# A change to a kernel

A Trainium2 kernel in Tile for eight cores. Each change is traced through the code before it is run; then its result is given, and at the end why.

## The inputs

From the reference program:

~~~python
kernel_name = 'mk_adaln_d1_jaxref_r8_ed7e6e'
~~~

The reference program's inputs, by name, type and shape, before any split over the cores:

~~~text
L0_attn_x: bfloat16 [16, 512, 128]
L0_attn_norm_g: bfloat16 [128]
L0_attn_norm_b: bfloat16 [128]
L0_attn_f_Win: bfloat16 [512, 128]
L0_attn_f_convw: bfloat16 [256, 1, 4]
L0_attn_f_convb: bfloat16 [256]
L0_attn_f_Wx: bfloat16 [40, 256]
L0_attn_f_Wdt: bfloat16 [256, 8]
L0_attn_f_bdt: bfloat16 [256]
L0_attn_f_Alog: bfloat16 [256, 16]
L0_attn_f_D: bfloat16 [256]
L0_attn_f_Wout: bfloat16 [128, 256]
L0_attn_b_Win: bfloat16 [512, 128]
L0_attn_b_convw: bfloat16 [256, 1, 4]
L0_attn_b_convb: bfloat16 [256]
L0_attn_b_Wx: bfloat16 [40, 256]
L0_attn_b_Wdt: bfloat16 [256, 8]
L0_attn_b_bdt: bfloat16 [256]
L0_attn_b_Alog: bfloat16 [256, 16]
L0_attn_b_D: bfloat16 [256]
L0_attn_b_Wout: bfloat16 [128, 256]
L0_ffn_gate_w: bfloat16 [128, 8]
L0_ffn_ew1: bfloat16 [8, 128, 256]
L0_ffn_ew2: bfloat16 [8, 128, 256]
L0_ffn_ew3: bfloat16 [8, 256, 128]
L0_ffn_sw1: bfloat16 [128, 256]
L0_ffn_sw2: bfloat16 [128, 256]
L0_ffn_sw3: bfloat16 [256, 128]
L0_c: bfloat16 [16, 128]
L0_wmod: bfloat16 [128, 768]
~~~

## The kernel

This version passes the check below.

~~~python
import concourse.bass as bass
import concourse.tile as tile
from concourse import mybir
F32 = mybir.dt.float32
BF = mybir.dt.bfloat16
ALU = mybir.AluOpType
ACT = mybir.ActivationFunctionType
ET = mybir.EngineType
PSUM = bass.MemoryType.PSUM
SH = ("core_a", "core_b", "hbm")
DIRS = ("f", "b")
LA = 12
NH = 3
def input_shard_spec():
    return {"L0_attn_x": (SH, None, None), "L0_c": (SH, None)}
def kernel(tc, ins, outs):
    with (
        tc.tile_pool(name="cst", bufs=1) as cst,
        tc.tile_pool(name="wk", bufs=2) as wk,
        tc.tile_pool(name="pb", bufs=3, space=PSUM) as pbp,
        tc.tile_pool(name="py", bufs=2, space=PSUM) as pyp,
        tc.tile_pool(name="pa", bufs=1, space=PSUM) as pap,
        tc.tile_pool(name="pm", bufs=2, space=PSUM) as pmp,
        tc.tile_pool(name="dr", bufs=1, space=bass.MemoryType.DRAM) as drp,
        tc.manual_schedule(engines={ET.Activation, ET.DVE, ET.Pool, ET.PE}),
    ):
        body(tc, ins, outs, cst, wk, pbp, pyp, pap, pmp, drp)
def body(tc, ins, outs, cst, wk, pbp, pyp, pap, pmp, drp):
    nc = tc.nc
    out = outs[0]
    nd = ins["L0_attn_x"]
    V, S, P, PE = nc.vector, nc.scalar, nc.gpsimd, nc.tensor
    def pm(dtype=F32, n=512):
        return pmp.tile([128, n], dtype, name="pm", tag="pm")
    def pb_(dtype=F32, n=512):
        return pbp.tile([128, n], dtype, name="pb", tag="pb")
    xs = [cst.tile([128, 4, 128], BF, name=f"xs{b}") for b in range(2)]
    def load_x(eng, b):
        eng.dma_start(xs[b][:].rearrange("p (c j) d -> p c j d", c=2), nd[b].rearrange("(c p j) d -> p c j d", c=2, p=128))
    cT = cst.tile([128, 2], BF, name="cT")
    nc.sync.dma_start(cT[:], ins["L0_c"][:, :].rearrange("b k -> k b"))
    load_x(nc.sync, 0)
    wmod = cst.tile([128, 768], BF, name="wmod")
    S.dma_start(wmod[:], ins["L0_wmod"][:, :])
    W = {}
    def load_w(eng, z):
        p = f"L0_attn_{z}_"
        w = W[z] = {}
        w["Win"] = cst.tile([128, 4, 128], BF, name=f"Win{z}")
        eng.dma_start(w["Win"][:], ins[p + "Win"][:, :].rearrange("(c e) d -> e c d", e=128))
        sm = w["sm"] = cst.tile([128, 2, 23], BF, name=f"sm{z}")
        eng.dma_start(sm[:, :, 0:4], ins[p + "convw"][:, :, :].rearrange("(h p) o j -> p h (o j)", p=128))
        eng.dma_start(sm[:, :, 4:5], ins[p + "convb"][:].rearrange("(h p o) -> p h o", p=128, o=1))
        w["Wx"] = cst.tile([40, 256], BF, name=f"Wx{z}")
        eng.dma_start(w["Wx"][:], ins[p + "Wx"][:, :])
        w["Wdt"] = cst.tile([128, 2, 8], BF, name=f"Wdt{z}")
        eng.dma_start(w["Wdt"][:], ins[p + "Wdt"][:, :].rearrange("(h p) r -> p h r", p=128))
        eng.dma_start(sm[:, :, 5:6], ins[p + "bdt"][:].rearrange("(h p o) -> p h o", p=128, o=1))
        eng.dma_start(sm[:, :, 6:7], ins[p + "D"][:].rearrange("(h p o) -> p h o", p=128, o=1))
        eng.dma_start(sm[:, :, 7:23], ins[p + "Alog"][:, :].rearrange("(h p) n -> p h n", p=128))
    ngb = cst.tile([128, 2], BF, name="ngb")
    load_w(nc.sync, "f")
    P.dma_start(ngb[:, 0:1], ins["L0_attn_norm_g"][:].rearrange("(p o) -> p o", o=1))
    P.dma_start(ngb[:, 1:2], ins["L0_attn_norm_b"][:].rearrange("(p o) -> p o", o=1))
    load_w(nc.sync, "b")
    load_x(nc.sync, 1)
    ones = cst.tile([128, 4], BF, name="ones")
    V.memset(ones[:], 1.0)
    one32 = cst.tile([128, 1], F32, name="one32")
    V.memset(one32[:], 1.0)
    idb = cst.tile([128, 128], BF, name="idb")
    idf = cst.tile([128, 128], F32, name="idf")
    def diag(o, i, n):
        P.affine_select(
            out=o, in_=i.unsqueeze(2).to_broadcast([128, n, 128]), pattern=[[0, n], [-1, 128]],
            base=0, channel_multiplier=1, compare_op=ALU.is_equal, fill=0.0)
    diag(idb[:].unsqueeze(1), ones[:, 0:1], 1)
    mhalf = cst.tile([128, 8], F32, name="mhalf")
    V.memset(mhalf[:], -0.5)
    ngf = cst.tile([128, 2], F32, name="ngf")
    xnT = [cst.tile([128, 518], BF, name=f"xnT{b}") for b in range(2)]
    for b in range(2):
        P.memset(xnT[b][:, 0:3], 0.0)
        P.memset(xnT[b][:, 515:518], 0.0)
    one_r = cst.tile([1, 128], BF, name="one_r")
    V.memset(one_r[:], 1.0)
    inc_r = cst.tile([1, 384], BF, name="inc_r")
    V.memset(inc_r[:], 0.0)
    V.memset(inc_r[:, 128:256], 1.0)
    sc = cst.tile([128, 2], F32, name="sc")
    S.activation(sc[:], mhalf[:, 0:2], ACT.Silu)
    S.activation(sc[:], cT[:], ACT.Silu)
    s2 = cst.tile([128, 2, 2], BF, name="s2")
    scb = [cst.tile([128, 2, 128], BF, name=f"scb{b}") for b in range(2)]
    mod = cst.tile([128, 2, 768], F32, name="mod")
    def mod_s():
        V.tensor_copy(s2[:, 0], sc[:])
        V.tensor_tensor(out=s2[:, 1], in0=sc[:], in1=s2[:, 0], op=ALU.subtract)
        for b in range(2):
            V.tensor_copy(scb[b][:], s2[:, :, b].unsqueeze(2).to_broadcast([128, 2, 128]))
    def mod_mm(b, q, pool=pm):
        ps = pool()
        PE.matmul(ps[:, 0:384], lhsT=one_r[:], rhs=inc_r[:], start=True, stop=False)
        for i in range(2):
            PE.matmul(ps[:, 0:384], lhsT=scb[b][:, i, :], rhs=wmod[:, q * 384:(q + 1) * 384], start=False, stop=(i == 1))
        S.activation(mod[:, b, q * 384:(q + 1) * 384], ps[:, 0:384], ACT.Copy)
    def M(b, i):
        return mod[:, b, i * 128:(i + 1) * 128]
    def bc4(b, i):
        return M(b, i).unsqueeze(1).to_broadcast([128, 4, 128])
    def gates():
        g = mod[:].rearrange("p b (i d) -> p b i d", i=6)[:, :, 2::3, :]
        sg = wk.tile([128, 2, 2, 128], F32, name="sg", tag="h2", bufs=1)
        ng = wk.tile([128, 2, 2, 128], F32, name="ng", tag="o1", bufs=1)
        V.tensor_scalar(out=sg[:], in0=g, scalar1=0.0, scalar2=2.0, op0=ALU.is_ge, op1=ALU.mult)
        V.tensor_scalar(out=ng[:], in0=g, scalar1=-1.0, scalar2=0.25, op0=ALU.mult, op1=ALU.max)
        V.tensor_tensor(out=ng[:], in0=ng[:], in1=g, op=ALU.max)
        V.scalar_tensor_tensor(out=g, in0=sg[:], scalar=-1.0, in1=ng[:], op0=ALU.add, op1=ALU.mult)
    def stats(src):
        st = wk.tile([128, 4, 6], F32, name="st")
        mv = wk.tile([128, 4, 2], F32, name="mv")
        rs = wk.tile([128, 4], F32, name="rs")
        for j in range(4):
            V.bn_stats(out=st[:, j, :], in_=src[:, j, :])
        for j in range(4):
            V.bn_aggr(out=mv[:, j, :], in_=st[:, j, :])
        V.tensor_scalar_add(rs[:], mv[:, :, 1], 1e-5)
        P.tensor_tensor(out=rs[:], in0=rs[:], in1=mhalf[:, 0:4], op=ALU.pow)
        return mv, rs
    def apply(dst, src, b, isc, ish, mv, rs):
        for j in range(4):
            V.scalar_tensor_tensor(out=dst[:, j, :], in0=src[:, j, :], scalar=mv[:, j, 0:1], in1=M(b, isc), op0=ALU.subtract, op1=ALU.mult)
        for j in range(4):
            V.scalar_tensor_tensor(out=dst[:, j, :], in0=dst[:, j, :], scalar=rs[:, j:j + 1], in1=M(b, ish), op0=ALU.mult, op1=ALU.add)
    xg = [cst.tile([128, 4, 128], F32, name=f"xg{b}") for b in range(2)]
    hs = {}
    sts = {}
    def norm1s(b):
        sts[b] = stats(xs[b])
    def norm1a(b):
        h = hs[b] = wk.tile([128, 4, 128], F32, name="h")
        apply(h, xs[b], b, 1, 0, *sts[b])
        sts[b] = stats(h)
    def norm2a(b):
        h = hs[b]
        xh = wk.tile([128, 4, 128], BF, name="xh", bufs=1)
        mv, rs = sts[b]
        for j in range(4):
            V.tensor_scalar(out=xh[:, j, :], in0=h[:, j, :], scalar1=mv[:, j, 0:1], scalar2=rs[:, j:j + 1], op0=ALU.subtract, op1=ALU.mult)
        sts[b, 0] = xh
    def norm2t(b):
        ps = sts[b, 1] = pm(BF)
        for j in range(4):
            PE.transpose(ps[:, j * 128:(j + 1) * 128], sts[b, 0][:, j, :], idb[:])
    def norm2b(b):
        S.activation(
            xnT[b][:, 3:515].rearrange("d (c p j) -> d c j p", c=2, j=2),
            sts[b, 1][:].rearrange("d (c j p) -> d c j p", c=2, j=2), ACT.Identity, scale=ngf[:, 0:1], bias=ngf[:, 1:2])
    def norm_x(b):
        V.tensor_tensor(out=xg[b][:], in0=hs[b][:], in1=bc4(b, 2), op=ALU.mult)
        V.tensor_tensor(out=xg[b][:], in0=xg[b][:], in1=xs[b][:], op=ALU.add)
    def prep_s(z):
        smf = W[z]["smf"] = cst.tile([128, 2, 23], F32, name=f"smf{z}")
        V.tensor_copy(smf[:, :, 0:5], W[z]["sm"][:, :, 0:5])
    def prep_s2(z):
        V.tensor_copy(W[z]["smf"][:, :, 5:23], W[z]["sm"][:, :, 5:23])
    def prep_d(z):
        w = W[z]
        for hf in range(2):
            dw = w["dw", hf] = wk.tile([128, 4, 128], BF, name="dw")
            diag(dw[:], w["smf"][:, hf, 0:4], 4)
    def prep_w(z):
        w = W[z]
        WT = w["WT"] = cst.tile([128, 2, 4, 128], BF, name=f"WT{z}")
        for hf in range(2):
            ps = pb_()
            for j in range(4):
                PE.matmul(ps[:, j * 128:(j + 1) * 128], lhsT=w["Win"][:, hf, :], rhs=w["dw", hf][:, j, :], start=True, stop=True)
            S.activation(WT[:, hf], ps[:].rearrange("p (j e) -> p j e", j=4), ACT.Copy)
    def prep_x(z):
        w = W[z]
        ps = pm(BF)
        for hf in range(2):
            PE.transpose(ps[:, hf * 40:(hf + 1) * 40], w["Wx"][:, hf * 128:(hf + 1) * 128], idb[0:40, 0:40])
        for hf in range(2):
            PE.transpose(ps[0:8, 128 + hf * 128:256 + hf * 128], w["Wdt"][:, hf, :], idb[:])
        WxT = w["WxT"] = cst.tile([128, 2, 40], BF, name=f"WxT{z}")
        WdT = w["WdT"] = cst.tile([8, 256], BF, name=f"WdT{z}")
        S.activation(WxT[:].rearrange("p h r -> p (h r)"), ps[:, 0:80], ACT.Copy)
        S.activation(WdT[:], ps[0:8, 128:384], ACT.Copy)
        ps = pm(BF)
        for hf in range(2):
            PE.transpose(ps[:, hf * 128:(hf + 1) * 128], w["Win"][:, 2 + hf, :], idb[:])
        WzT = w["WzT"] = cst.tile([128, 256], BF, name=f"WzT{z}")
        S.activation(WzT[:], ps[:, 0:256], ACT.Copy)
    def prep_D(z):
        dD = W[z]["dD"] = cst.tile([128, 2, 128], BF, name=f"dD{z}")
        diag(dD[:], W[z]["smf"][:, :, 6], 2)
    def prep_wout(z):
        w = W[z]
        Wout = cst.tile([128, 256], BF, name=f"Wout{z}")
        nc.sync.dma_start(Wout[:], ins[f"L0_attn_{z}_Wout"][:, :])
        ps = pm(BF)
        for hf in range(2):
            PE.transpose(ps[:, hf * 128:(hf + 1) * 128], Wout[:, hf * 128:(hf + 1) * 128], idb[:])
        WoT = cst.tile([128, 256], BF, name=f"WoT{z}")
        S.activation(WoT[:], ps[:, 0:256], ACT.Copy)
        w["WoG"] = [cst.tile([128, 2, 128], BF, name=f"WoG{z}{b}") for b in range(2)]
        for b in range(2):
            P.tensor_tensor(out=w["WoG"][b][:], in0=WoT[:].rearrange("p (h d) -> p h d", h=2),
                            in1=M(b, 2).unsqueeze(1).to_broadcast([128, 2, 128]), op=ALU.mult)
    u = [[cst.tile([128, 2, 512], BF, name=f"u{b}{zi}") for zi in range(2)] for b in range(2)]
    zs = [[cst.tile([128, 2, 512], BF, name=f"zs{b}{zi}") for zi in range(2)] for b in range(2)]
    def in_u(b, zi, hf, pool=pm):
        w = W[DIRS[zi]]
        ps = pool()
        for j in range(4):
            s = j if zi == 0 else 6 - j
            PE.matmul(ps[:], lhsT=w["WT"][:, hf, j, :], rhs=xnT[b][:, s:s + 512], start=(j == 0), stop=(j == 3))
        S.activation(u[b][zi][:, hf], ps[:], ACT.Silu, bias=w["smf"][:, hf, 4:5])
    def in_z(b, zi, hf, pool=pm):
        w = W[DIRS[zi]]
        ps = pool()
        PE.matmul(ps[:], lhsT=w["WzT"][:, hf * 128:(hf + 1) * 128], rhs=xnT[b][:, 3:515], start=True, stop=True)
        S.activation(zs[b][zi][:, hf], ps[:], ACT.Silu)
    dts = {}
    Bg = {}
    Cg = {}
    Cbt = {}
    xds = {}
    A = [cst.tile([128, 2, 16], F32, name=f"A{zi}") for zi in range(2)]
    cdr = drp.tile([2, 2, 16, 512], BF, name="cdr")
    def xproj(b, zi):
        w = W[DIRS[zi]]
        uu = u[b][zi]
        ps = pm()
        for hf in range(2):
            PE.matmul(ps[0:40, :], lhsT=w["WxT"][:, hf, :], rhs=uu[:, hf, :], start=(hf == 0), stop=(hf == 1))
        xds[b, zi, 1] = ps
        ps = xds[b, zi, 2] = pm()
        for tt in range(4):
            for hf in range(2):
                PE.matmul(ps[:, tt * 32:(tt + 1) * 32], lhsT=uu[:, hf, tt * 128:(tt + 1) * 128],
                          rhs=w["WxT"][:, hf, 8:40], start=(hf == 0), stop=(hf == 1))
    def xproj_e(b, zi):
        xd = xds[b, zi] = wk.tile([40, 512], BF, name="xd")
        V.tensor_copy(xd[:], xds[b, zi, 1][0:40, :])
        nc.sync.dma_start(cdr[zi, b], xd[24:40, :])
        ps = xds[b, zi, 2]
        pv = ps[:, 0:128].rearrange("p (t n) -> p t n", t=4)
        bg = Bg[b, zi] = wk.tile([128, 4, 4, 4], BF, name="Bg")
        V.tensor_copy(bg[:].rearrange("p g t n -> p t g n"), pv[:, :, 0:16].rearrange("p t (g n) -> p t g n", g=4))
        cg = Cg[b, zi] = wk.tile([128, 4, 4], BF, name="Cg")
        V.tensor_copy(cg[:], pv[:, :, 16::4])
    def load_C(b, zi, g):
        Cb = Cbt[b, zi, g] = cst.tile([128, 3, 512], BF, name="Cb", tag="Cb", bufs=5)
        nc.sync.dma_start(Cb[:], cdr[zi, b, 4 * g + 1:4 * g + 4].unsqueeze(0).to_broadcast([128, 3, 512]))
    def dtproj(b, zi, hf):
        w = W[DIRS[zi]]
        if hf == 0:
            dts[b, zi] = cst.tile([128, 2, 512], F32, name="dt", tag="dt", bufs=3)
        ps = pm()
        PE.matmul(ps[:], lhsT=w["WdT"][:, hf * 128:(hf + 1) * 128], rhs=xds[b, zi][0:8, :], start=True, stop=True)
        S.activation(dts[b, zi][:, hf], ps[:], ACT.Softplus, bias=w["smf"][:, hf, 5:6])
    dgt = {}
    dgc = {}
    duT = {}
    pys = {}
    a_t = {}
    b_t = {}
    hh_t = {}
    units = [(0, 0, 0), (0, 0, 1), (0, 1, 0), (0, 1, 1), (1, 0, 0), (1, 0, 1), (1, 1, 0), (1, 1, 1)]
    zdr = drp.tile([5, 128, 128, 16], BF, name="zdr")
    def zero_diag():
        zt = cst.tile([128, 128, 16], BF, name="dgt", tag="dgt", bufs=6)
        V.memset(zt[:], 0.0)
        for g in range(5):
            nc.sync.dma_start(zdr[g], zt[:])
    def diag_bc(b, zi, g):
        t = cst.tile([128, 128, 16], BF, name="dgt", tag="dgt", bufs=6)
        src = (Bg[b, zi][:, g] if g < 4 else Cg[b, zi][:]).rearrange("p t n -> p (t n)")
        if (b, zi) == (0, 0):
            tv = t[:].rearrange("p e r -> p (e r)").rearrange("p (r e) -> p r e", r=16)
            diag(tv, src, 16)
            dgt[b, zi, g] = lambda tt, q, tv=tv: tv[:, tt * 4 + q, :]
        else:
            dgt[b, zi, g] = lambda tt, q, t=t: t[:, :, tt * 4 + q]
            base = zdr[g]
            dd = bass.AP(tensor=base.tensor, offset=base.offset, ap=[[129 * 16, 128], [1, 16]])
            nc.sync.dma_start(dd, src)
            nc.sync.dma_start(t[:], zdr[g])
    def prep_unit(ui):
        b, zi, hf = units[ui]
        du = duT[ui, 0] = wk.tile([128, 512], BF, name="du", bufs=1)
        V.tensor_tensor(out=du[:], in0=dts[b, zi][:, hf], in1=u[b][zi][:, hf], op=ALU.mult)
    def prep_unit_t(ui):
        du = duT[ui, 0]
        ps = pm(BF)
        for tt in range(4):
            PE.transpose(ps[:, tt * 128:(tt + 1) * 128], du[:, tt * 128:(tt + 1) * 128], idb[:])
        duT[ui] = wk.tile([128, 512], BF, name="duT")
        S.activation(duT[ui][:], ps[:], ACT.Copy)
    def emit_a(k):
        ui, n = divmod(k, 16)
        b, zi, hf = units[ui]
        a_t[k] = cst.tile([128, 512], BF, name="a", tag="a", bufs=14)
        S.activation(a_t[k][:], dts[b, zi][:, hf], ACT.Exp, scale=A[zi][:, hf, n:n + 1])
    def loc(k):
        ui, n = divmod(k, 16)
        return (ui, n, *units[ui], *divmod(n, 4))
    def pb_mm(k):
        ui, n, b, zi, hf, g, q = loc(k)
        pb = b_t[k] = pb_()
        for tt in range(4):
            PE.matmul(pb[:, tt * 128:(tt + 1) * 128], lhsT=duT[ui][:, tt * 128:(tt + 1) * 128], rhs=dgt[b, zi, g](tt, q), start=True, stop=True)
    def scan(k):
        ui, n, b, zi, hf, g, q = loc(k)
        if q == 0:
            hh_t[ui, g, 0] = wk.tile([128, 512], BF, name="hq")
            dst = hh_t[ui, g, 0][:]
        else:
            if q == 1:
                hh_t[ui, g] = wk.tile([128, 3, 512], BF, name="hh", bufs=NH)
            dst = hh_t[ui, g][:, q - 1, :]
        a, pb = a_t[k], b_t[k]
        if zi == 0:
            V.tensor_tensor_scan(out=dst, data0=a[:], data1=pb[:], initial=0.0, op0=ALU.mult, op1=ALU.add)
        else:
            V.tensor_tensor_scan(out=dst[:, ::-1], data0=a[:, ::-1], data1=pb[:, ::-1], initial=0.0, op0=ALU.mult, op1=ALU.add)
    def c_trans(k):
        ui, n, b, zi, hf, g, q = loc(k)
        if n == 0:
            pys[ui] = pyp.tile([128, 512], F32, name="py")
            PE.matmul(pys[ui][:], lhsT=W[DIRS[zi]]["dD"][:, hf, :], rhs=u[b][zi][:, hf], start=True, stop=False, skip_group_check=True)
        ps = pm(BF)
        for tt in range(4):
            PE.transpose(ps[:, tt * 128:(tt + 1) * 128], hh_t[ui, g, 0][:, tt * 128:(tt + 1) * 128], idb[:])
        hqT = hh_t[ui, g, 1] = wk.tile([128, 512], BF, name="hqT")
        S.activation(hqT[:], ps[:], ACT.Copy)
    def c_mm(k):
        ui, n, b, zi, hf, g, q = loc(k)
        hqT = hh_t[ui, g, 1]
        for tt in range(4):
            PE.matmul(pys[ui][:, tt * 128:(tt + 1) * 128], lhsT=hqT[:, tt * 128:(tt + 1) * 128], rhs=dgt[b, zi, 4](tt, g), start=False, stop=False, skip_group_check=True)
    def h_c(k):
        ui, n, b, zi, hf, g, q = loc(k)
        hc = hh_t[ui, g, 2] = wk.tile([128, 3, 512], BF, name="hc")
        eng = V if k == 127 else P
        eng.tensor_tensor(out=hc[:], in0=hh_t[ui, g][:], in1=Cbt[b, zi, g][:], op=ALU.mult)
    def n_sum(k):
        ui, n, b, zi, hf, g, q = loc(k)
        for i in range(3):
            PE.matmul(pys[ui][:], lhsT=idb[:], rhs=hh_t[ui, g, 2][:, i, :], start=False, stop=(g == 3 and i == 2), skip_group_check=True)
    def fin_unit(ui):
        b, zi, hf = units[ui]
        V.tensor_tensor(out=zs[b][zi][:, hf], in0=zs[b][zi][:, hf], in1=pys[ui][:], op=ALU.mult)
    x1 = [cst.tile([128, 4, 128], F32, name=f"x1{b}") for b in range(2)]
    acc_bf = [cst.tile([128, 4, 128], BF, name=f"acc{b}") for b in range(2)]
    hT = cst.tile([128, 512], BF, name="hT")
    lT = cst.tile([128, 512], BF, name="lT")
    wg = cst.tile([128, 4, 8], F32, name="wg")
    xsT = cst.tile([128, 8, 512], BF, name="xsT")
    gw = cst.tile([128, 8], BF, name="gw")
    w1 = cst.tile([128, 9, 256], BF, name="w1")
    w2 = cst.tile([128, 9, 256], BF, name="w2")
    w3 = cst.tile([128, 9, 2, 128], BF, name="w3")
    h2s = {}
    ex = {}
    def load_moe():
        e = nc.sync
        e.dma_start(gw[:], ins["L0_ffn_gate_w"][:, :])
        e.dma_start(w1[:, 8, :], ins["L0_ffn_sw1"][:, :])
        e.dma_start(w2[:, 8, :], ins["L0_ffn_sw2"][:, :])
        e.dma_start(w3[:, 8, :, :], ins["L0_ffn_sw3"][:, :].rearrange("(k h) d -> h k d", h=128))
        e.dma_start(w1[:, 0:8, :], ins["L0_ffn_ew1"][:, :, :].rearrange("e d h -> d e h"))
        e.dma_start(w2[:, 0:8, :], ins["L0_ffn_ew2"][:, :, :].rearrange("e d h -> d e h"))
        for kk in range(2):
            e.dma_start(w3[:, 0:8, kk, :], ins["L0_ffn_ew3"][:, kk * 128:(kk + 1) * 128, :].rearrange("e h d -> h e d"))
    def outproj(b):
        ps = pm()
        for j in range(4):
            c, jj = divmod(j, 2)
            for zi, z in enumerate(DIRS):
                for hf in range(2):
                    PE.matmul(ps[:, j * 128:(j + 1) * 128], lhsT=zs[b][zi][:, hf, c * 256 + jj:(c + 1) * 256:2], rhs=W[z]["WoG"][b][:, hf, :],
                              start=(zi == 0 and hf == 0), stop=(zi == 1 and hf == 1))
        sts[b, 3] = ps
    def add_x1(b):
        ps = sts[b, 3]
        V.tensor_tensor(out=x1[b][:], in0=xg[b][:], in1=ps[:].rearrange("p (j d) -> p j d", j=4), op=ALU.add)
    def norm3s(b):
        sts[b] = stats(x1[b])
    def norm3a(b):
        h2 = h2s[b] = wk.tile([128, 4, 128], F32, name="h2", bufs=1)
        apply(h2, x1[b], b, 4, 3, *sts[b])
        h2b = h2s[b, 1] = wk.tile([128, 4, 128], BF, name="h2b", bufs=1)
        P.tensor_copy(h2b[:], h2[:])
    def norm3t(b):
        ps = sts[b, 1] = pm()
        for j in range(4):
            PE.transpose(ps[:, j * 128:(j + 1) * 128], h2s[b][:, j, :], idf[:])
    def norm3b(b):
        S.activation(hT[:], sts[b, 1][:], ACT.Copy)
    def norm3c(b):
        V.tensor_tensor(out=lT[:], in0=sts[b, 1][:], in1=hT[:], op=ALU.subtract)
    def norm3d(b):
        lgp = sts[b, 2] = pm()
        for j in range(4):
            PE.matmul(lgp[:, j * 8:(j + 1) * 8], lhsT=hT[:, j * 128:(j + 1) * 128], rhs=gw[:], start=True, stop=False)
            PE.matmul(lgp[:, j * 8:(j + 1) * 8], lhsT=lT[:, j * 128:(j + 1) * 128], rhs=gw[:], start=False, stop=True)
    def gating_a(b):
        lg = sts["lg"] = wk.tile([128, 4, 8], F32, name="lg", bufs=1)
        V.tensor_copy(lg[:].rearrange("p j e -> p (j e)"), sts[b, 2][:, 0:32])
        mx = sts["mx"] = wk.tile([128, 4, 8], F32, name="mx", bufs=1)
        for j in range(4):
            V.max(out=mx[:, j, :], in_=lg[:, j, :])
        th = sts["th"] = wk.tile([128, 4], F32, name="th", bufs=1)
        V.tensor_tensor(out=th[:], in0=mx[:, :, 0], in1=mx[:, :, 1], op=ALU.subtract)
        S.activation(th[:], th[:], ACT.Tanh, scale=0.5)
    def gating_b(b):
        lg, mx, th = sts["lg"], sts["mx"], sts["th"]
        p2 = wk.tile([128, 4], F32, name="p2", bufs=1)
        m1 = wk.tile([128, 4, 8], F32, name="m1", bufs=1)
        m2 = wk.tile([128, 4, 8], F32, name="m2", bufs=1)
        b8 = lambda t: t.unsqueeze(2).to_broadcast([128, 4, 8])
        V.tensor_tensor(out=m1[:], in0=lg[:], in1=b8(mx[:, :, 0]), op=ALU.is_ge)
        V.tensor_tensor(out=m2[:], in0=lg[:], in1=b8(mx[:, :, 1]), op=ALU.is_ge)
        V.tensor_scalar(out=p2[:], in0=th[:], scalar1=-0.5, scalar2=0.5, op0=ALU.mult, op1=ALU.add)
        V.tensor_tensor(out=m1[:], in0=m1[:], in1=b8(th[:]), op=ALU.mult)
        V.tensor_tensor(out=m2[:], in0=m2[:], in1=b8(p2[:]), op=ALU.mult)
        V.tensor_tensor(out=wg[:], in0=m1[:], in1=m2[:], op=ALU.add)
    def route_d(b, j):
        dg = h2s[b, 2, j] = wk.tile([128, 8, 128], BF, name="dgw")
        diag(dg[:], wg[:, j, :], 8)
    def route(b, j, e4, last):
        dg = h2s[b, 2, j]
        ps = pb_() if last else pm()
        for e in range(4):
            PE.matmul(ps[:, e * 128:(e + 1) * 128], lhsT=h2s[b, 1][:, j, :], rhs=dg[:, e4 * 4 + e, :], start=True, stop=True)
        o, i = xsT[:, e4 * 4:e4 * 4 + 4, j * 128:(j + 1) * 128], ps[:].rearrange("p (e t) -> p e t", e=4)
        if last and e4:
            V.tensor_copy(o, i)
        else:
            S.activation(o, i, ACT.Copy)
    def expert_a(b, ei, hf, last):
        e = (8, 0, 1, 2, 3, 4, 5, 6, 7)[ei]
        if ei == 0 and hf == 0:
            ex["acc"] = pap.tile([128, 512], F32, name="pa")
        gx = hT[:] if e == 8 else xsT[:, e]
        p1 = pb_() if last else pm()
        PE.matmul(p1[:], lhsT=w1[:, e, hf * 128:(hf + 1) * 128], rhs=hT[:], start=True, stop=True)
        p2 = pm()
        PE.matmul(p2[:], lhsT=w2[:, e, hf * 128:(hf + 1) * 128], rhs=gx, start=True, stop=True)
        sl = wk.tile([128, 512], BF, name="sl", bufs=4)
        S.activation(sl[:], p1[:], ACT.Silu)
        x2 = p2
        if not last:
            x2 = wk.tile([128, 512], BF, name="x2", bufs=4)
            S.activation(x2[:], p2[:], ACT.Copy)
        ex[ei, hf] = sl, x2
    def expert_b(b, ei, hf):
        e = (8, 0, 1, 2, 3, 4, 5, 6, 7)[ei]
        sl, x2 = ex[ei, hf]
        pr = wk.tile([128, 512], BF, name="pr", bufs=3)
        V.tensor_tensor(out=pr[:], in0=sl[:], in1=x2[:], op=ALU.mult)
        ex[ei, hf, 1] = pr
    def expert_c(b, ei, hf):
        e = (8, 0, 1, 2, 3, 4, 5, 6, 7)[ei]
        pr = ex[ei, hf, 1]
        for j in range(4):
            PE.matmul(ex["acc"][:, j * 128:(j + 1) * 128], lhsT=pr[:, j * 128:(j + 1) * 128], rhs=w3[:, e, hf, :],
                      start=(ei == 0 and j == 0 and hf == 0), stop=(ei == 8 and hf == 1), skip_group_check=True)
    def finish(b):
        o1 = wk.tile([128, 4, 128], F32, name="o1", bufs=1)
        V.tensor_tensor(out=o1[:], in0=bc4(b, 5), in1=ex["acc"][:].rearrange("p (j d) -> p j d", j=4), op=ALU.mult)
        V.tensor_tensor(out=acc_bf[b][:], in0=o1[:], in1=x1[b][:], op=ALU.add)
    def gather(b):
        every = cst.tile([128, 8, 512], BF, name="every", tag="every", bufs=1)
        with tc.collective(replica_groups=[list(range(8))], shared_outs=[every[:]], sems=1) as cc:
            (recv,) = cc.sems
            cc.remote_dma_broadcast_einops(every[:], acc_bf[b][:].rearrange("p j d -> p (j d)"), remote_sem=recv, repeat="R p f -> S p R f")
            cc.wait_inc(recv, 16, acquire=[every[:]])
        for c in range(2):
            (nc.sync, nc.scalar)[c].dma_start(
                out=out[:, :, :].rearrange("(r b) (c p j) d -> b c p r (j d)", b=2, c=2, p=128)[b, c],
                in_=every[:].rearrange("p r (c f) -> c p r f", c=2)[c])
    norm1s(0)
    mod_s()
    mod_mm(0, 0, pb_)
    prep_s("f")
    prep_d("f")
    prep_x("f")
    norm1a(0)
    prep_w("f")
    V.tensor_copy(ngf[:], ngb[:])
    prep_s2("f")
    norm2a(0)
    norm2t(0)
    norm2b(0)
    prep_s("b")
    prep_s2("b")
    prep_d("b")
    in_u(0, 0, 0, pb_)
    in_u(0, 0, 1, pb_)
    prep_x("b")
    prep_w("b")
    norm1s(1)
    xproj(0, 0)
    xproj_e(0, 0)
    for g in range(4):
        load_C(0, 0, g)
    prep_D("f")
    prep_D("b")
    in_u(0, 1, 0, pb_)
    in_u(0, 1, 1, pb_)
    diag_bc(0, 0, 0)
    diag_bc(0, 0, 1)
    diag_bc(0, 0, 4)
    dtproj(0, 0, 0)
    dtproj(0, 0, 1)
    prep_unit(0)
    xproj(0, 1)
    prep_unit_t(0)
    xproj_e(0, 1)
    dtproj(0, 1, 0)
    dtproj(0, 1, 1)
    for zi, z in enumerate(DIRS):
        S.activation(A[zi][:], W[z]["smf"][:, :, 7:23], ACT.Exp)
        V.tensor_scalar(out=A[zi][:], in0=A[zi][:], scalar1=-1.0, scalar2=None, op0=ALU.mult)
    side = {}
    hold = set()
    def at(k, f, *a):
        side.setdefault(k, []).append(lambda: f(*a))
    at(0, zero_diag)
    at(2, load_moe)
    at(3, diag_bc, 0, 0, 2)
    at(6, mod_mm, 1, 0)
    at(7, diag_bc, 0, 0, 3)
    at(7, mod_mm, 0, 1)
    at(8, mod_mm, 1, 1)
    at(10, norm1a, 1)
    at(12, gates)
    at(15, norm2a, 1)
    at(17, norm2t, 1)
    at(18, norm2b, 1)
    for i, (zi, hf) in enumerate([(0, 0), (0, 1), (1, 0), (1, 1)]):
        at(20 + i // 2, in_z, 0, zi, hf)
        at(22 + i // 2, in_u, 1, zi, hf)
        at(24 + i // 2, in_z, 1, zi, hf)
    hold.update((20, 21, 22, 23, 24, 25))
    at(27, prep_wout, "f")
    at(28, norm_x, 0)
    at(29, prep_wout, "b")
    at(30, norm_x, 1)
    at(31, lambda: diag(idf[:].unsqueeze(1), one32[:, 0:1], 1))
    at(38, xproj, 1, 0)
    at(39, xproj_e, 1, 0)
    at(40, xproj, 1, 1)
    at(41, xproj_e, 1, 1)
    for i, (zi, hf) in enumerate([(0, 0), (0, 1), (1, 0), (1, 1)]):
        at(43 + i // 2, dtproj, 1, zi, hf)
    hold.update((43, 44))
    for ui in range(1, 8):
        b, zi, hf = units[ui]
        at(ui * 16 - 6, prep_unit, ui)
        at(ui * 16 - 4, prep_unit_t, ui)
        at(ui * 16 + 8, fin_unit, ui - 1)
        if hf == 0:
            for g in range(4):
                at(ui * 16 - 12 + 4 * g, load_C, b, zi, g)
                at(ui * 16 - 12 + 4 * g, diag_bc, b, zi, g)
                if g == 0:
                    at(ui * 16 - 11, diag_bc, b, zi, 4)
    at(73, outproj, 0)
    at(74, add_x1, 0)
    at(74, norm3s, 0)
    at(78, norm3a, 0)
    at(81, norm3t, 0)
    at(82, norm3b, 0)
    at(84, norm3c, 0)
    at(85, norm3d, 0)
    at(86, gating_a, 0)
    at(88, gating_b, 0)
    for j in range(4):
        at(88 + 2 * j, route_d, 0, j)
        for e4 in range(2):
            at(91 + 2 * j + e4, route, 0, j, e4, False)
    for i in range(18):
        ei, hf = divmod(i, 2)
        c, r = divmod(i, 6)
        k = (99, 109, 118)[c] + r
        if c < 2:
            hold.add(k)
        at(k, expert_a, 0, ei, hf, False)
        at(k + 3, expert_b, 0, ei, hf)
        at(k + 4, expert_c, 0, ei, hf)
    at(129, finish, 0)
    at(129, gather, 0)
    ka = 0
    while ka < 3:
        emit_a(ka)
        ka += 1
    pb_mm(0)
    pb_mm(1)
    for k in range(133):
        if k not in hold:
            for _ in range(2):
                if ka < min(128, k + LA + 1):
                    emit_a(ka)
                    ka += 1
        if k + 2 < 128:
            pb_mm(k + 2)
        if k < 128:
            scan(k)
            if k % 4 == 3:
                h_c(k)
        if k >= 1 and (k - 1) % 4 == 0 and k - 1 < 128:
            c_trans(k - 1)
        if k >= 4 and (k - 4) % 4 == 0 and k - 4 < 128:
            c_mm(k - 4)
        kk = k - (6 if k < 122 else 5)
        if kk >= 0 and kk % 4 == 3 and kk < 123:
            n_sum(kk)
        for f in side.get(k, ()):
            f()
    n_sum(123)
    n_sum(127)
    fin_unit(7)
    outproj(1)
    add_x1(1)
    norm3s(1)
    norm3a(1)
    norm3t(1)
    norm3b(1)
    norm3c(1)
    norm3d(1)
    gating_a(1)
    gating_b(1)
    for j in range(4):
        route_d(1, j)
        route(1, j, 0, True)
        route(1, j, 1, True)
    for i in range(20):
        if i < 18:
            expert_a(1, i // 2, i % 2, True)
        if 1 <= i < 19:
            expert_b(1, (i - 1) // 2, (i - 1) % 2)
        if i >= 2:
            expert_c(1, (i - 2) // 2, (i - 2) % 2)
    finish(1)
    gather(1)
~~~

## The check

Each version is built for the chip and then run in the instruction-level simulator with its race detector on. The run must end, and the outputs must be finite and agree with the reference within bounds. A version can fail by a data race, a semaphore race, a deadlock, NaN or inf, wrong values, a read of memory that it has not written, or a refusal by the build. The simulator fills memory that was never written with NaN and refuses most reads of bytes that still belong to an earlier tile. Tile gives a tile its slot at its first write; tiles of one tag take their slots in the order in which the code first writes them, while other ready work may be reordered; a deadlock over slots is found when the kernel is built.

## Change 1, to the kernel above

~~~diff
--- before.py
+++ after.py
@@ -43,13 +43,19 @@
     wmod = cst.tile([128, 768], BF, name="wmod")
     S.dma_start(wmod[:], ins["L0_wmod"][:, :])
     W = {}
-    def load_w(eng, z):
+    def load_win(eng, z):
         p = f"L0_attn_{z}_"
         w = W[z] = {}
         w["Win"] = cst.tile([128, 4, 128], BF, name=f"Win{z}")
         eng.dma_start(w["Win"][:], ins[p + "Win"][:, :].rearrange("(c e) d -> e c d", e=128))
         sm = w["sm"] = cst.tile([128, 2, 23], BF, name=f"sm{z}")
         eng.dma_start(sm[:, :, 0:4], ins[p + "convw"][:, :, :].rearrange("(h p) o j -> p h (o j)", p=128))
+    def load_w(eng, z, skip):
+        if not skip:
+            load_win(eng, z)
+        p = f"L0_attn_{z}_"
+        w = W[z]
+        sm = w["sm"]
         eng.dma_start(sm[:, :, 4:5], ins[p + "convb"][:].rearrange("(h p o) -> p h o", p=128, o=1))
         w["Wx"] = cst.tile([40, 256], BF, name=f"Wx{z}")
         eng.dma_start(w["Wx"][:], ins[p + "Wx"][:, :])
@@ -59,10 +65,9 @@
         eng.dma_start(sm[:, :, 6:7], ins[p + "D"][:].rearrange("(h p o) -> p h o", p=128, o=1))
         eng.dma_start(sm[:, :, 7:23], ins[p + "Alog"][:, :].rearrange("(h p) n -> p h n", p=128))
     ngb = cst.tile([128, 2], BF, name="ngb")
-    load_w(nc.sync, "f")
+    load_w(nc.sync, "f", 0)
     P.dma_start(ngb[:, 0:1], ins["L0_attn_norm_g"][:].rearrange("(p o) -> p o", o=1))
     P.dma_start(ngb[:, 1:2], ins["L0_attn_norm_b"][:].rearrange("(p o) -> p o", o=1))
-    load_w(nc.sync, "b")
     load_x(nc.sync, 1)
     ones = cst.tile([128, 4], BF, name="ones")
     V.memset(ones[:], 1.0)
@@ -90,6 +95,8 @@
     sc = cst.tile([128, 2], F32, name="sc")
     S.activation(sc[:], mhalf[:, 0:2], ACT.Silu)
     S.activation(sc[:], cT[:], ACT.Silu)
+    load_win(S, "b")
+    load_w(nc.sync, "b", 1)
     s2 = cst.tile([128, 2, 2], BF, name="s2")
     scb = [cst.tile([128, 2, 128], BF, name=f"scb{b}") for b in range(2)]
     mod = cst.tile([128, 2, 768], F32, name="mod")
@@ -157,8 +164,8 @@
             xnT[b][:, 3:515].rearrange("d (c p j) -> d c j p", c=2, j=2),
             sts[b, 1][:].rearrange("d (c j p) -> d c j p", c=2, j=2), ACT.Identity, scale=ngf[:, 0:1], bias=ngf[:, 1:2])
     def norm_x(b):
-        V.tensor_tensor(out=xg[b][:], in0=hs[b][:], in1=bc4(b, 2), op=ALU.mult)
-        V.tensor_tensor(out=xg[b][:], in0=xg[b][:], in1=xs[b][:], op=ALU.add)
+        P.tensor_tensor(out=xg[b][:], in0=hs[b][:], in1=bc4(b, 2), op=ALU.mult)
+        P.tensor_tensor(out=xg[b][:], in0=xg[b][:], in1=xs[b][:], op=ALU.add)
     def prep_s(z):
         smf = W[z]["smf"] = cst.tile([128, 2, 23], F32, name=f"smf{z}")
         V.tensor_copy(smf[:, :, 0:5], W[z]["sm"][:, :, 0:5])
@@ -292,7 +299,7 @@
     def prep_unit(ui):
         b, zi, hf = units[ui]
         du = duT[ui, 0] = wk.tile([128, 512], BF, name="du", bufs=1)
-        V.tensor_tensor(out=du[:], in0=dts[b, zi][:, hf], in1=u[b][zi][:, hf], op=ALU.mult)
+        (P if ui else V).tensor_tensor(out=du[:], in0=dts[b, zi][:, hf], in1=u[b][zi][:, hf], op=ALU.mult)
     def prep_unit_t(ui):
         du = duT[ui, 0]
         ps = pm(BF)
@@ -429,47 +436,52 @@
         V.tensor_tensor(out=m1[:], in0=m1[:], in1=b8(th[:]), op=ALU.mult)
         V.tensor_tensor(out=m2[:], in0=m2[:], in1=b8(p2[:]), op=ALU.mult)
         V.tensor_tensor(out=wg[:], in0=m1[:], in1=m2[:], op=ALU.add)
-    def route_d(b, j):
+    def route_d(b, j, eng=None):
         dg = h2s[b, 2, j] = wk.tile([128, 8, 128], BF, name="dgw")
-        diag(dg[:], wg[:, j, :], 8)
-    def route(b, j, e4, last):
+        if eng is None:
+            diag(dg[:], wg[:, j, :], 8)
+        else:
+            eng.tensor_tensor(out=dg[:], in0=idb[:].unsqueeze(1).to_broadcast([128, 8, 128]),
+                              in1=wg[:, j, :].unsqueeze(2).to_broadcast([128, 8, 128]), op=ALU.mult)
+    def route(b, j, e4, pool, eng):
         dg = h2s[b, 2, j]
-        ps = pb_() if last else pm()
+        ps = pool()
         for e in range(4):
             PE.matmul(ps[:, e * 128:(e + 1) * 128], lhsT=h2s[b, 1][:, j, :], rhs=dg[:, e4 * 4 + e, :], start=True, stop=True)
         o, i = xsT[:, e4 * 4:e4 * 4 + 4, j * 128:(j + 1) * 128], ps[:].rearrange("p (e t) -> p e t", e=4)
-        if last and e4:
+        if eng is V:
             V.tensor_copy(o, i)
         else:
             S.activation(o, i, ACT.Copy)
-    def expert_a(b, ei, hf, last):
-        e = (8, 0, 1, 2, 3, 4, 5, 6, 7)[ei]
-        if ei == 0 and hf == 0:
+    def ex_1(e, hf, dst, pool):
+        p1 = pool()
+        PE.matmul(p1[:], lhsT=w1[:, e, hf * 128:(hf + 1) * 128], rhs=hT[:], start=True, stop=True)
+        S.activation(dst, p1[:], ACT.Silu)
+    def ex_2(e, hf, dst, pool):
+        p2 = pool()
+        PE.matmul(p2[:], lhsT=w2[:, e, hf * 128:(hf + 1) * 128], rhs=hT[:] if e == 8 else xsT[:, e], start=True, stop=True)
+        if dst is None:
+            return p2[:]
+        S.activation(dst, p2[:], ACT.Copy)
+        return dst
+    def ex_3(e, hf, pr):
+        first, last = (e, hf) == (8, 0), (e, hf) == (7, 1)
+        if first:
             ex["acc"] = pap.tile([128, 512], F32, name="pa")
-        gx = hT[:] if e == 8 else xsT[:, e]
-        p1 = pb_() if last else pm()
-        PE.matmul(p1[:], lhsT=w1[:, e, hf * 128:(hf + 1) * 128], rhs=hT[:], start=True, stop=True)
-        p2 = pm()
-        PE.matmul(p2[:], lhsT=w2[:, e, hf * 128:(hf + 1) * 128], rhs=gx, start=True, stop=True)
-        sl = wk.tile([128, 512], BF, name="sl", bufs=4)
-        S.activation(sl[:], p1[:], ACT.Silu)
-        x2 = p2
-        if not last:
-            x2 = wk.tile([128, 512], BF, name="x2", bufs=4)
-            S.activation(x2[:], p2[:], ACT.Copy)
-        ex[ei, hf] = sl, x2
-    def expert_b(b, ei, hf):
-        e = (8, 0, 1, 2, 3, 4, 5, 6, 7)[ei]
-        sl, x2 = ex[ei, hf]
-        pr = wk.tile([128, 512], BF, name="pr", bufs=3)
-        V.tensor_tensor(out=pr[:], in0=sl[:], in1=x2[:], op=ALU.mult)
-        ex[ei, hf, 1] = pr
-    def expert_c(b, ei, hf):
-        e = (8, 0, 1, 2, 3, 4, 5, 6, 7)[ei]
-        pr = ex[ei, hf, 1]
         for j in range(4):
             PE.matmul(ex["acc"][:, j * 128:(j + 1) * 128], lhsT=pr[:, j * 128:(j + 1) * 128], rhs=w3[:, e, hf, :],
-                      start=(ei == 0 and j == 0 and hf == 0), stop=(ei == 8 and hf == 1), skip_group_check=True)
+                      start=(first and j == 0), stop=last, skip_group_check=True)
+    def moe0_a(e, hf):
+        if hf == 0:
+            ex["sl", e] = wk.tile([128, 2, 512], BF, name="sl")
+            ex["x2", e] = wk.tile([128, 2, 512], BF, name="x2")
+        ex_1(e, hf, ex["sl", e][:, hf], pm)
+        ex_2(e, hf, ex["x2", e][:, hf], pm)
+    def moe0_b(e):
+        P.tensor_tensor(out=ex["sl", e][:], in0=ex["sl", e][:], in1=ex["x2", e][:], op=ALU.mult)
+    def moe0_c(e):
+        for hf in range(2):
+            ex_3(e, hf, ex["sl", e][:, hf])
     def finish(b):
         o1 = wk.tile([128, 4, 128], F32, name="o1", bufs=1)
         V.tensor_tensor(out=o1[:], in0=bc4(b, 5), in1=ex["acc"][:].rearrange("p (j d) -> p j d", j=4), op=ALU.mult)
@@ -484,8 +496,8 @@
             (nc.sync, nc.scalar)[c].dma_start(
                 out=out[:, :, :].rearrange("(r b) (c p j) d -> b c p r (j d)", b=2, c=2, p=128)[b, c],
                 in_=every[:].rearrange("p r (c f) -> c p r f", c=2)[c])
+    mod_s()
     norm1s(0)
-    mod_s()
     mod_mm(0, 0, pb_)
     prep_s("f")
     prep_d("f")
@@ -494,72 +506,85 @@
     prep_w("f")
     V.tensor_copy(ngf[:], ngb[:])
     prep_s2("f")
+    S.activation(A[0][:], W["f"]["smf"][:, :, 7:23], ACT.Exp)
+    S.activation(sc[:], sc[:], ACT.Silu)
     norm2a(0)
     norm2t(0)
     norm2b(0)
+    in_u(0, 0, 0, pb_)
+    in_u(0, 0, 1, pb_)
+    V.tensor_scalar(out=A[0][:], in0=A[0][:], scalar1=-1.0, scalar2=None, op0=ALU.mult)
     prep_s("b")
     prep_s2("b")
+    norm1s(1)
+    prep_D("f")
     prep_d("b")
-    in_u(0, 0, 0, pb_)
-    in_u(0, 0, 1, pb_)
-    prep_x("b")
-    prep_w("b")
-    norm1s(1)
+    mod_mm(1, 0)
+    norm1a(1)
     xproj(0, 0)
     xproj_e(0, 0)
     for g in range(4):
         load_C(0, 0, g)
-    prep_D("f")
-    prep_D("b")
-    in_u(0, 1, 0, pb_)
-    in_u(0, 1, 1, pb_)
+    prep_w("b")
     diag_bc(0, 0, 0)
-    diag_bc(0, 0, 1)
-    diag_bc(0, 0, 4)
+    norm2a(1)
     dtproj(0, 0, 0)
     dtproj(0, 0, 1)
     prep_unit(0)
-    xproj(0, 1)
     prep_unit_t(0)
-    xproj_e(0, 1)
-    dtproj(0, 1, 0)
-    dtproj(0, 1, 1)
-    for zi, z in enumerate(DIRS):
-        S.activation(A[zi][:], W[z]["smf"][:, :, 7:23], ACT.Exp)
-        V.tensor_scalar(out=A[zi][:], in0=A[zi][:], scalar1=-1.0, scalar2=None, op0=ALU.mult)
+    norm2t(1)
+    norm2b(1)
+    diag_bc(0, 0, 4)
+    diag_bc(0, 0, 1)
+    prep_D("b")
     side = {}
     hold = set()
     def at(k, f, *a):
         side.setdefault(k, []).append(lambda: f(*a))
+    def hat(k, f, *a):
+        at(k, f, *a)
+        hold.add(k)
+    def A_b():
+        S.activation(A[1][:], W["b"]["smf"][:, :, 7:23], ACT.Exp)
+    def A_bn():
+        V.tensor_scalar(out=A[1][:], in0=A[1][:], scalar1=-1.0, scalar2=None, op0=ALU.mult)
     at(0, zero_diag)
     at(2, load_moe)
     at(3, diag_bc, 0, 0, 2)
-    at(6, mod_mm, 1, 0)
+    at(5, prep_x, "b")
+    at(6, mod_mm, 0, 1)
     at(7, diag_bc, 0, 0, 3)
-    at(7, mod_mm, 0, 1)
-    at(8, mod_mm, 1, 1)
-    at(10, norm1a, 1)
-    at(12, gates)
-    at(15, norm2a, 1)
-    at(17, norm2t, 1)
-    at(18, norm2b, 1)
-    for i, (zi, hf) in enumerate([(0, 0), (0, 1), (1, 0), (1, 1)]):
-        at(20 + i // 2, in_z, 0, zi, hf)
-        at(22 + i // 2, in_u, 1, zi, hf)
-        at(24 + i // 2, in_z, 1, zi, hf)
-    hold.update((20, 21, 22, 23, 24, 25))
+    at(7, mod_mm, 1, 1)
+    at(8, A_b)
+    at(10, A_bn)
+    hat(10, in_u, 0, 1, 0)
+    hat(10, in_u, 0, 1, 1)
+    hat(11, in_z, 0, 0, 0)
+    hat(11, in_z, 0, 0, 1)
+    hat(12, in_u, 1, 0, 0)
+    hat(12, in_u, 1, 0, 1)
+    hat(13, in_u, 1, 1, 0)
+    hat(13, in_u, 1, 1, 1)
+    at(14, xproj, 0, 1)
+    at(15, xproj_e, 0, 1)
+    at(16, xproj, 1, 0)
+    at(17, xproj_e, 1, 0)
+    hat(18, dtproj, 0, 1, 0)
+    hat(18, dtproj, 0, 1, 1)
+    hat(19, dtproj, 1, 0, 0)
+    hat(19, dtproj, 1, 0, 1)
+    at(24, gates)
     at(27, prep_wout, "f")
     at(28, norm_x, 0)
     at(29, prep_wout, "b")
     at(30, norm_x, 1)
     at(31, lambda: diag(idf[:].unsqueeze(1), one32[:, 0:1], 1))
-    at(38, xproj, 1, 0)
-    at(39, xproj_e, 1, 0)
-    at(40, xproj, 1, 1)
-    at(41, xproj_e, 1, 1)
-    for i, (zi, hf) in enumerate([(0, 0), (0, 1), (1, 0), (1, 1)]):
-        at(43 + i // 2, dtproj, 1, zi, hf)
-    hold.update((43, 44))
+    for i, (b, zi, hf) in enumerate([(0, 1, 0), (0, 1, 1), (1, 0, 0), (1, 0, 1), (1, 1, 0), (1, 1, 1)]):
+        hat(36 + i // 2, in_z, b, zi, hf)
+    at(44, xproj, 1, 1)
+    at(45, xproj_e, 1, 1)
+    hat(52, dtproj, 1, 1, 0)
+    hat(52, dtproj, 1, 1, 1)
     for ui in range(1, 8):
         b, zi, hf = units[ui]
         at(ui * 16 - 6, prep_unit, ui)
@@ -584,16 +609,15 @@
     for j in range(4):
         at(88 + 2 * j, route_d, 0, j)
         for e4 in range(2):
-            at(91 + 2 * j + e4, route, 0, j, e4, False)
+            at(91 + 2 * j + e4, route, 0, j, e4, pm, S)
     for i in range(18):
-        ei, hf = divmod(i, 2)
+        e, hf = (8, 0, 1, 2, 3, 4, 5, 6, 7)[i // 2], i % 2
         c, r = divmod(i, 6)
-        k = (99, 109, 118)[c] + r
-        if c < 2:
-            hold.add(k)
-        at(k, expert_a, 0, ei, hf, False)
-        at(k + 3, expert_b, 0, ei, hf)
-        at(k + 4, expert_c, 0, ei, hf)
+        k = (99, 109, 117)[c] + r
+        (hat if c < 2 else at)(k, moe0_a, e, hf)
+        if hf:
+            at(k + 1, moe0_b, e)
+            at(k + 5, moe0_c, e)
     at(129, finish, 0)
     at(129, gather, 0)
     ka = 0
@@ -633,19 +657,54 @@
     norm3t(1)
     norm3b(1)
     norm3c(1)
+    EX = [(e, hf) for e in (8, 0, 1, 2, 3, 4, 5, 6, 7) for hf in range(2)]
+    sl = {}
+    def tail_1(i):
+        if i < 14:
+            sl[i] = cst.tile([128, 512], BF, name="a", tag="a", bufs=14)[:]
+        else:
+            if i % 2 == 0:
+                sl["t"] = wk.tile([128, 2, 512], BF, name="sl")
+            sl[i] = sl["t"][:, i % 2]
+        ex_1(*EX[i], sl[i], pb_)
+    tail_1(0)
+    tail_1(1)
     norm3d(1)
     gating_a(1)
+    p2 = {}
+    p2[0] = ex_2(*EX[0], None, pm)
+    p2[1] = ex_2(*EX[1], None, pm)
+    for i in range(2, 6):
+        tail_1(i)
     gating_b(1)
     for j in range(4):
-        route_d(1, j)
-        route(1, j, 0, True)
-        route(1, j, 1, True)
-    for i in range(20):
+        route_d(1, j, None if j % 2 == 0 else V)
+    def tail_p(i):
+        V.tensor_tensor(out=sl[i], in0=sl[i], in1=p2[i], op=ALU.mult)
+    tail_p(0)
+    tail_p(1)
+    for i in range(6, 10):
+        tail_1(i)
+    ex_3(*EX[0], sl[0])
+    ex_3(*EX[1], sl[1])
+    for j in range(4):
+        route(1, j, 0, pm, S)
+        route(1, j, 1, pm, V)
+    for i in range(10, 14):
+        tail_1(i)
+    def py_():
+        return pyp.tile([128, 512], F32, name="py")
+    for i in range(2, 20):
         if i < 18:
-            expert_a(1, i // 2, i % 2, True)
-        if 1 <= i < 19:
-            expert_b(1, (i - 1) // 2, (i - 1) % 2)
-        if i >= 2:
-            expert_c(1, (i - 2) // 2, (i - 2) % 2)
+            if i + 12 < 18:
+                tail_1(i + 12)
+            if i % 2:
+                p2[i] = ex_2(*EX[i], None, pm)
+            else:
+                p2[i] = ex_2(*EX[i], wk.tile([128, 2, 512], BF, name="x2")[:, 0], py_)
+        if 3 <= i < 19:
+            tail_p(i - 1)
+        if i >= 4:
+            ex_3(*EX[i - 2], sl[i - 2])
     finish(1)
     gather(1)
~~~

### Trace

1. Hunks in order.
 - `load_w` splits into `load_win` and the rest; "b" loads move after the Silu of `cT`, with Win and convw on the ACT queue.
 - `norm_x` and `prep_unit` (ui ≥ 1) move to Pool.
 - `route_d` gains an engine, `route` a pool and an engine.
 - `expert_a/b/c` become `ex_1/2/3` and `moe0_a/b/c`. Tags `sl` and `x2` become [128,2,512] with the default `bufs`; `pr` goes.
 - The prologue and the `at` table are reordered; `A[0]` is computed early, `A[1]` at k=8 and 10.
 - The k=99..122 table places `moe0_a`, `moe0_b`, `moe0_c`.
 - The tail uses tags `a`, `sl`, `x2`, `dgw` and pools pb, pm, py.

2. Weight loads. `load_win(S, "b")` creates `W["b"]` and `sm`; `load_w(nc.sync, "b", 1)` then reads `W[z]` and `w["sm"]`. `prep_s("b")` and `prep_s2("b")` come later, so every column 0:23 of `smb` has a writer before its read. The DMAs write plain matching dtypes. Nothing is lost here.

3. Pool operands. `norm_x` reads `hs`, `mod`, `xs`, `xg`; `prep_unit` reads `dts` and `u`; `moe0_b` reads `sl` and `x2`. All are SBUF tiles. The Trainium skill's PSUM page bars GpSimd from PSUM, and none of these operands is PSUM, so that bar does not touch these.

4. Reordered prologue. Does a name get read before it exists? `mod_mm(1, 0)` precedes `norm1a(1)`, which reads `M(1,1)` and `M(1,0)`, columns 0:256 of the half q=0. `A[0]` is negated before the first `emit_a`. `prep_w("b")` has `dw` from `prep_d("b")`. `prep_x("b")` at k=5 gives `WxT`, `WdT`, `WzT` before `xproj(0,1)` at 14 and `dtproj` at 18. `A[1]` is ready at 10; its first use is unit 2, k=32 (emitted from about 20). All names resolve.

5. Ring tags in the prologue. `Bg` has 2 slots: (0,0), (0,1) at k=15, (1,0) at 17. The third needs (0,0) free; its last reader is `diag_bc(0,0,3)` at 7. The fourth, (1,1) at 45, needs (0,1), last read at k=32. `dt` has 3: (1,1) at 52 needs (0,0), whose last `emit_a` belongs to k=31. `xproj(1,0)` at 16 fills both pm slots and `c_trans(16)` on PE at 17 waits for `xproj_e(1,0)` on V at 17; V needs only `scan(17)` first, whose pb product was issued at 15. No cycle among these.

6. The MoE table, first trips. i=0: k=99, `moe0_a(8,0)`. i=1: k=100, `moe0_a(8,1)`, with `moe0_b(8)` at 101 and `moe0_c(8)` at 105. i=2,3: k=101,102 for e=0, `moe0_b(0)` at 103, `moe0_c(0)` at 107. i=4: k=103, `moe0_a(1,0)`; i=5: k=104, `moe0_a(1,1)`.
 Slots of `sl`: `wk.tile([128, 2, 512], BF, name="sl")` carries no `bufs`, so wk's 2 apply. e=8 takes slot 0, e=0 slot 1, e=1 needs slot 0 back.

7. When is slot 0 free? `moe0_b` writes its product in place into `ex["sl", e]`, and `moe0_c` reads it: `ex_3(e, hf, ex["sl", e][:, hf])`. So e=8's tile lives until PE has run `ex_3(8,*)` at k=105. The first write of e=1's tile is the Silu in `ex_1` at k=103 on ACT. ACT thus waits at 103 for PE work written at 105.

8. Can PE get to 105? pm has 2 slots. At 103, p1(1,0) takes one and p2(1,0) the other. p1(1,0) is released by the blocked Silu; p2(1,0) by the ACT copy behind it. At 104, `moe0_a(1,1)` first writes another pm tile on PE, which needs the slot of p1(1,0). PE is in `tc.manual_schedule(engines={... ET.PE})`, so its code order stands, and `ex_3(8,0)` comes after this matmul. Cycle: ACT Silu(1,0) → PE ex_3(8) → PE p1(1,1) → ACT Silu(1,0). It does not depend on timing.

9. Does `x2` relieve or repeat this? e=1's `x2` needs e=8's, freed by `moe0_b(8)` on Pool at 101. That one is free in time, so `x2` is no obstacle; `sl` alone closes the cycle. The replaced code freed `sl` in `expert_b`, with 4 slots and a separate `pr`, so the in-place product is what lengthened the life.

10. The tail, `dgw`. It also has 2 slots. `route_d(1, j, None if j % 2 == 0 else V)` runs for all j before any `route(1, ...)`. j=2 (Pool) needs j=0's slot, j=3 (V) needs j=1's, each released only by `route` matmuls on PE. V's order is route_d(1,1), route_d(1,3), `tail_p(0)`, `tail_p(1)`. PE's order is `ex_3(*EX[0], sl[0])`, `ex_3(*EX[1], sl[1])`, then `route`. `ex_3` needs `tail_p(0)`, which stands behind route_d(1,3), which needs `route(1,1,*)`. A second cycle. Letting PE run `route` early would not break it: `route` takes pm, and both pm slots hold `p2[0]` and `p2[1]` until `tail_p(0)` and `tail_p(1)`.

11. Rest of the tail. `tail_1` for i < 14 takes 14 slots of `a`, free after the scans; i=14..17 use two `sl` tiles. `py_` tiles take slots freed by earlier units. `tail_p` reads one PSUM tensor and one SBUF tensor, or two SBUF ones, within VectorE's limit of one PSUM input. The new `route_d` on V multiplies SBUF `idb` by SBUF `wg`, both from partition 0. `ex_3` keeps the single start at (8,0), j=0. Per-partition space does not grow: `sl` and `x2` stay 4 KiB each and `pr` is gone.

12. Weighing. No illegal operand, unwritten read or wrong index was found. Two slot cycles stand: `sl` at k=103..105, met first, and `dgw` in the tail. Both rest on per-engine code order under the manual schedule, and both are certain on every schedule that keeps that order. The forecast is a deadlock, found over slots when the kernel is built.

Verdict before the run: it deadlocks (chance of passing: 4 in 100).

### Result

The version deadlocked.

~~~text
concourse.bass_interp.DeadlockException: Deadlock detected!
Tile sl_2269 (needed by I-2273, InstActivation from kernel.py::459) is waiting for a slot of tag 'sl' (without tag= or offset=, a tile's tag is its name) of pool 'wk' (bufs=2); all of that tag's slots are held by sl_2197, sl_2240.
Tile pm_2289 (needed by I-2290, InstMatmult from kernel.py::458) is waiting for a slot of tag 'pm' (without tag= or offset=, a tile's tag is its name) of pool 'pm' (bufs=2); all of that tag's slots are held by pm_2271, pm_2274.
If the tiles on a line above must be live at the same time, raise bufs= for their tag or give some of them another tag.
Core 0, ins I-2276, InstActivation from kernel.py::465 deadlocked waiting for instruction I-2273, InstActivation from kernel.py::459 to start in instruction I-2276
Core 0, ins I-2291, InstActivation from kernel.py::459 deadlocked waiting for instruction I-2290, InstMatmult from kernel.py::458 to complete in instruction I-2291
Core 0, ins I-2291, InstActivation from kernel.py::459 deadlocked waiting for instruction I-2276, InstActivation from kernel.py::465 to start in instruction I-2291
Core 0, ins I-2293, InstMatmult from kernel.py::462 deadlocked waiting for instruction I-2290, InstMatmult from kernel.py::458 to start in instruction I-2293
Core 0, ins I-2294, InstActivation from kernel.py::465 deadlocked waiting for instruction I-2293, InstMatmult from kernel.py::462 to complete in instruction I-2294
Core 0, ins I-2294, InstActivation from kernel.py::465 deadlocked waiting for instruction I-2291, InstActivation from kernel.py::459 to start in instruction I-2294
Core 0, ins I-2294, InstActivation from kernel.py::465 deadlocked waiting for instruction I-2290, InstMatmult from kernel.py::458 to start in instruction I-2294
Core 0, ins I-2296, InstActivation from kernel.py::314 deadlocked waiting for instruction I-2294, InstActivation from kernel.py::465 to start in instruction I-2296
[cut]
~~~

## Trying a fix

Steps 7 and 8 found it: sl_2269 is e=1's tile, awaited by Silu I-2273, and pm_2289 belongs to matmul I-2290 of p1(1,1). Three `sl` slots span 103 to 105. Step 10's `dgw` cycle is mended too, by writing j=2 and 3 after `route` frees slots.

~~~diff
--- before.py
+++ after.py
@@ -474,5 +474,5 @@
     def moe0_a(e, hf):
         if hf == 0:
-            ex["sl", e] = wk.tile([128, 2, 512], BF, name="sl")
+            ex["sl", e] = wk.tile([128, 2, 512], BF, name="sl", bufs=3)
             ex["x2", e] = wk.tile([128, 2, 512], BF, name="x2")
         ex_1(e, hf, ex["sl", e][:, hf], pm)
@@ -665,5 +665,5 @@
         else:
             if i % 2 == 0:
-                sl["t"] = wk.tile([128, 2, 512], BF, name="sl")
+                sl["t"] = wk.tile([128, 2, 512], BF, name="sl", bufs=3)
             sl[i] = sl["t"][:, i % 2]
         ex_1(*EX[i], sl[i], pb_)
@@ -678,5 +678,5 @@
         tail_1(i)
     gating_b(1)
-    for j in range(4):
+    for j in range(2):
         route_d(1, j, None if j % 2 == 0 else V)
     def tail_p(i):
@@ -691,4 +691,6 @@
         route(1, j, 0, pm, S)
         route(1, j, 1, pm, V)
+        if j < 2:
+            route_d(1, j + 2, None if j % 2 == 0 else V)
     for i in range(10, 14):
         tail_1(i)
~~~

With three slots, e=2 at 109 reuses the tile read at 105, and every later reuse also follows its `moe0_c`. In the tail, `tail_p(0)` no longer stands behind route_d(1,3). `sl` grows to 6 KiB per partition, but the removed `pr` held 3 KiB, so the total stays 1 KiB below the passing kernel. The main risk is a fault beyond these cycles, in the reordered prologue or tail, that the stopped run never reached; none is visible. Chance of passing: 86 in 100.

The patched version passed the check.

The run confirms that both edits together build and pass; the patched version was not run on a chip. The `sl` slot cures the first cycle. No run tested the `dgw` move alone, so the need for it rests on step 10's count. It keeps the split between Pool and V, and the first writes of j=2 and 3 need slots that `route` frees in either order.

## Why change 1 failed

A tile waits at its first write for a free slot of its tag, and a slot is free only after the last use of its tile, here its last read. A product written in place moves that last read from `moe0_b` to `moe0_c`, on PE. Before the change 4 `sl` slots and a separate `pr` kept the Silu clear of it.

On a chip. The build stops while the instructions are being ordered, so no program exists and nothing reaches a chip.

The trace in hindsight. Steps 6 to 8 decided it and hold; the message confirms the `sl` and pm cycle. Step 11's count of space holds too: each `sl` or `x2` tile is 2 KiB per partition in two slots, so 4 KiB per tag, and three `pr` slots of 1 KiB went. The patched version spends 2 KiB of that on a third `sl` slot.

Step 12's count of two cycles is short. With two slots the `sl` cycle returns at k=113, where e=4 needs the tile of e=2 that `moe0_c(2)` reads at 115, and at k=121, where e=7 needs the tile of e=5 read at 123; each time the next `moe0_a` stands before that `moe0_c` on PE. The third slot removes these as well.

Step 10's cycle over `dgw` is absent from the printed part of the message. The patched version removes it by issuing `route_d(1, 2)` and `route_d(1, 3, V)` each after a `route` pair. No version with only the `sl` edit was run, so that cycle follows from the code order and is not shown by a run.

To carry over. When a product is written in place into a ring tile, recount the tag's slots up to the last reader of the product, and check whether the engine of that reader must first pass an instruction that waits on the engine of the next first write.
